# A change to a kernel

A Trainium2 kernel in raw Bass. Each change is traced through the code before it is run; then its result is given, and at the end why.

## The inputs

The reference program's inputs, by name, type and shape:

~~~text
x: float32 [16, 64, 512]
ctx_4096: float32 [16, 64, 512]
pos_BxS2: int32 [16, 64]
mask_BxSxS2_ik0: int32 [16, 64, 64]
L0_xattn_Wq: float32 [64, 64]
L0_xattn_bq: float32 [64]
L0_xattn_Wk: float32 [64, 64]
L0_xattn_bk: float32 [64]
L0_xattn_Wv: float32 [64, 64]
L0_xattn_bv: float32 [64]
L0_xattn_Wo: float32 [64, 64]
L0_xattn_bo: float32 [64]
L0_ffn_Wg: float32 [1376, 512]
L0_ffn_Wu: float32 [1376, 512]
L0_ffn_Wd: float32 [512, 1376]
L0_ffn_ag: float32 [1376]
L0_ffn_au: float32 [1376]
L0_ffn_ad: float32 [512]
L1_xattn_Wq: float32 [512, 4096]
L1_xattn_Wk: float32 [512, 1024]
L1_xattn_Wv: float32 [512, 1024]
L1_xattn_Wo: float32 [4096, 512]
L1_ffn_gate_w: float32 [512, 8]
L1_ffn_expert_w: float32 [8, 512, 512]
~~~

## The kernel

This version passes the check below. Parts that the changes do not touch are left out, as marked.

~~~python
from contextlib import ExitStack
import concourse.bass as bass
import numpy as np
from concourse import mybir
F32 = mybir.dt.float32
F32R = mybir.dt.float32r
I32 = mybir.dt.int32
U32 = mybir.dt.uint32
ALU = mybir.AluOpType
ACT = mybir.ActivationFunctionType
AX_X = mybir.AxisListType.X
P = 128
BATCH, SEQ, E = 16, 64, 512
TT = BATCH * SEQ // P
EC = E // P
EPS = 1e-5
WARM_UP = 7
WH, WD, WIN = 8, 8, 16
BLK = 16
KEYS = 2 * BLK
PAD = WIN // 2
UNIT_T = 128
UNITS_PER_TILE = E // UNIT_T
# ... lines 24 to 26 left out
GRP = HEADS // KVH
QC = GRP * HD
KVC = 2 * HD
MAX_POS, THETA = 512, 10000.0
MASKED = -1e9
EXPERTS = 8
# ... lines 33 to 40 stand in the diff
    c[:, C_ID:C_HM] = np.eye(P)
    c[:, C_HM:C_HH] = (p[:, None] % SEQ) // WD == np.arange(WH)
    c[:, C_HH:C_BAND] = (p[:, None] % (SEQ // 2)) // WD == np.arange(WH // 2)
    j, t = np.arange(KEYS), p % BLK
    inside = (j[None] >= t[:, None]) & (j[None] < t[:, None] + WIN)
    c[:, C_BAND:C_IOTA] = np.where(inside, 0.0, -1e30)
    e = np.arange(EXPERTS)
    c[:, C_IOTA:C_BASE] = e
# ... lines 49 to 55 stand in the diff
def rotary_table():
    inv = (1.0 / np.float32(THETA) ** (np.arange(0, HD, 2, dtype=np.float32) / np.float32(HD))).astype(np.float32)
    f = np.arange(MAX_POS, dtype=np.float32)[:, None] * inv[None]
    return np.concatenate([np.cos(f), np.cos(f), np.sin(f), -np.sin(f)], -1).astype(np.float32)
def live(n, total):
    return not isinstance(n, int) or 0 <= n < total
# ... lines 62 to 76 left out
def views(room, *sizes):
    ends = np.cumsum(sizes).tolist()
    return [room[:, end - size:end] for end, size in zip(ends, sizes)]
def allocator(nc, stack):
    def sb(name, shape, dt=F32):
        return stack.enter_context(nc.sbuf_tensor(name, shape, dt))
    def sem(name):
        return stack.enter_context(nc.semaphore(name))
    return sb, sem
def norm_stats(nc, vec, src, tiles, stats, mv, veps, sem_stats, sem_aggr, sem_veps, loaded=None):
# ... lines 87 to 95 left out
    nc.vector.tensor_scalar(veps[:, some], mv[:, some, 1], EPS, None, ALU.add).then_inc(sem_veps, 1)
class NormedRows:
# ... lines 98 to 101 left out
    def __init__(self, nc, sh, st, name, rows):
        sem = allocator(nc, st)[1]
        self.nc, self.sh = nc, sh
        self.stats, self.mv, self.veps, self.std, self.rstd, self.spare = sh.norm_buffers
        self.rows = rows
        (self.counted, self.aggregated, self.eps_added, self.rooted, self.inverted, self.normed, self.transposed,
         self.high_done, self.low_done) = (sem(name + x) for x in
# ... lines 109 to 122 left out
    def aggregate(self, vec, t, slot):
        one = slice(slot, slot + 1)
        self.nc.vector.bn_aggr(self.mv[:, slot, :], self.stats[:, slot, :]).then_inc(self.aggregated, 1)
        vec.wait_ge(self.aggregated, t + 1)
        self.nc.vector.tensor_scalar(self.veps[:, one], self.mv[:, one, 1], EPS, None, ALU.add).then_inc(self.eps_added, 1)
    def root(self, act, t, slot):
        one = slice(slot, slot + 1)
        act.wait_ge(self.eps_added, t + 1)
        self.nc.scalar.activation(self.std[:, one], self.veps[:, one], ACT.Sqrt).then_inc(self.rooted, 1)
    def normalise(self, vec, t, slot):
        one = slice(slot, slot + 1)
        vec.wait_ge(self.rooted, t + 1)
        self.nc.vector.reciprocal(self.rstd[:, one], self.std[:, one]).then_inc(self.inverted, 1)
        vec.wait_ge(self.inverted, t + 1)
        self.nc.vector.tensor_scalar(self.row(t, slot).unsqueeze(1), self.sh.X[:, bass.ds(t, 1), :], self.mv[:, one, 0],
                                     self.rstd[:, one], ALU.subtract, ALU.mult).then_inc(self.normed, 1)
# ... lines 139 to 146 left out
    def high(self, act, t, bank):
        act.wait_ge(self.transposed, t + 3)
        self.nc.scalar.activation(self.sh.NTh[:, :, t * P:(t + 1) * P], bank.rearrange("p (c n) -> p c n", c=EC),
                                  ACT.Copy).then_inc(self.high_done, 1)
# ... lines 151 to 184 left out
def window_attention(nc, sh, d, norm, ffn):
# ... lines 186 to 189 left out
    with ExitStack() as st:
        sb, sem = allocator(nc, st)
# ... lines 192 to 211 left out
        blank = sb("wa_blank", [P, E])
# ... lines 213 to 219 left out
        x_loaded, ctx_loaded = ([part for a, b in LOADS for part in [sem(f"wa_{x}{a}")] * (b - a)] for x in ("x", "ctx"))
# ... lines 221 to 223 left out
        S = {x: sem("wa_" + x) for x in names}
        with nc.Block() as block:
            @block.sync
            def _(sp):
                def load(dst, name, done, a, b):
                    sp.dma_start(dst[:, a:b, :], d[name][2 * a:2 * b, :, :].rearrange("(t b) s e -> (b s) t e", b=2)
                                 ).then_inc(done[a], 16)
                load(sh.X, "x", x_loaded, *LOADS[0])
                sp.dma_start(sh.const[:], d["consts"][:, :C_BASE]).then_inc(S["const_loaded"], 16)
# ... lines 233 to 235 left out
                load(sh.CTX, "ctx", ctx_loaded, *LOADS[0])
                load(sh.X, "x", x_loaded, *LOADS[1])
                load(sh.CTX, "ctx", ctx_loaded, *LOADS[1])
                sp.wait_ge(S["zeroed"], 2)
                sp.wait_ge(S["const_loaded"], 16)
# ... lines 241 to 248 stand in the diff
                for _ in range(WARM_UP):
                    nc.tensor.matmul(PJ, wT[:, 0, :], wT[:].rearrange("p a b -> p (a b)"), start=True, stop=True)
                pe.wait_ge(S["const_loaded"], 16)
                pe.wait_ge(S["loaded"], 128)
                for b2 in range(2):
# ... lines 254 to 259 left out
                def project_context(t, which, done):
                    ctx = sh.CTX[:, bass.ds(t, 1), :].rearrange("p a e -> p (a e)")
                    nc.tensor.matmul(PJ, wT[:, which, :], ctx, start=True, stop=True).then_inc(done, 1)
                def step(n, u, t):
                    q = u % 4
                    if live(t + 1, TT):
                        if q == 0:
                            if not isinstance(t, int) or t >= 0:
                                pe.wait_ge(S["v_ready"], t + 1)
                            if not isinstance(t, int) or t >= 2:
                                pe.wait_ge(norm.low_done, t - 1)
# ... lines 271 to 279 left out
                    if q == 3 and live(t - 2, TT - 1):
                        if live(t + 1, TT):
                            pe.wait_ge(S["v_ready"], t + 2)
                        else:
                            pe.wait_ge(norm.low_done, t - 1)
# ... lines 285 to 310 left out
                    if live(n, UNITS):
                        for g in range(2):
                            for i in range(4):
                                for b2 in range(2):
                                    rows = slice(b2 * SEQ, (b2 + 1) * SEQ)
# ... lines 316 to 338 left out
                    if live(m, UNITS):
                        for g in range(2):
                            for quarter in range(4):
                                for i in range(4):
                                    rows = slice(i * KEYS, (i + 1) * KEYS)
# ... lines 344 to 352 left out
            def _(vec):
                def statistics(k, tiles):
# ... lines 355 to 357 left out
                    nc.vector.reciprocal(rstd[:, some], std[:, some]).then_inc(S["rstd"], 1)
                    vec.wait_ge(S["rstd"], k)
                statistics(1, range(FIRST))
                vec.wait_ge(S["const_loaded"], 16)
# ... lines 362 to 367 left out
                def normalise(t, slot):
                    if not isinstance(t, int) or t >= 2:
                        vec.wait_ge(S["q_mm"], t - 1)
                    one = bass.ds(t, 1)
                    nc.vector.tensor_scalar(xn[:, slot:slot + 1, :], sh.X[:, one, :], mv[:, one, 0], rstd[:, one],
                                            ALU.subtract, ALU.mult).then_inc(S["normed"], 1)
                def add_bias(t, which, mm, dst, ready):
                    vec.wait_ge(S[mm], t + 1)
                    nc.vector.tensor_scalar(dst, PJ, bias[:, which:which + 1], None, ALU.add).then_inc(S[ready], 1)
# ... lines 377 to 379 left out
                def step(n, u, t):
# ... lines 381 to 387 left out
                    if live(m, UNITS):
                        vec.wait_ge(S["banded"], m + 1)
                        nc.vector.reduce_max(mx[:, w, :], sm[:, w, :, :], AX_X).then_inc(S["maxed"], 1)
# ... lines 391 to 403 left out
                    if q == 1 and live(t - 2, TT - 1):
                        norm.count(vec, t - 2, slot)
                        norm.await_count(vec, t - 2)
# ... lines 407 to 412 left out
                    if live(m, UNITS):
                        vec.wait_ge(S["exped"], m + 1)
                        nc.vector.reduce_sum(su[:, w, :], sm[:, w, :, :], AX_X).then_inc(S["summed"], 1)
                        vec.wait_ge(S["summed"], m + 1)
                        nc.vector.reciprocal(rc[:, w, :], su[:, w, :]).then_inc(S["recip"], 1)
# ... lines 418 to 433 left out
                    if live(m, UNITS):
# ... lines 435 to 437 left out
                        nc.vector.scalar_tensor_tensor(x, AO.rearrange("p (a e) -> p a e", a=1), bias[:, 3:4], x,
                                                       ALU.add, ALU.add).then_inc(S["x_added"], 1)
                    m = n - 4
                    if live(m, UNITS):
# ... lines 442 to 445 left out
                        for h in range(HH):
                            part = OH[:, :, h * 2 * BLK:(h + 1) * 2 * BLK]
                            if h == 0:
                                nc.vector.tensor_scalar(own, part, hh4[:, h:h + 1], None, ALU.mult).then_inc(S["selected"], 1)
                            else:
                                vec.wait_ge(S["selected"], (HH - 1) * m + h)
                                nc.vector.scalar_tensor_tensor(own, part, hh4[:, h:h + 1], own, ALU.mult,
                                                               ALU.add).then_inc(S["selected" if h < HH - 1 else "oh_copied"], 1)
# ... lines 454 to 460 left out
            def _(gp):
                nc.gpsimd.memset(wT[:], 0.0).then_inc(S["zeroed"], 1)
                nc.gpsimd.memset(blank[:], 0.0).then_inc(S["zeroed"], 1)
                nc.gpsimd.memset(ffn.agu, 0.0).then_inc(ffn.agu_zeroed, 1)
                for padded in (kp, vp):
                    nc.gpsimd.memset(padded[:, :, 0:PAD], 0.0).then_inc(S["padded"], 1)
                    nc.gpsimd.memset(padded[:, :, PAD + E:], 0.0).then_inc(S["padded"], 1)
                norm.give_credits(gp)
                gp.wait_ge(S["const_loaded"], 16)
                def step(n, u, t):
# ... lines 471 to 477 left out
                    if live(m, UNITS):
                        gp.wait_ge(S["recip"], m + 1)
                        s = sm[:, w, :, :]
                        nc.gpsimd.tensor_tensor(s, s, rc[:, w, :].unsqueeze(2).broadcast_to([P, 16, KEYS]),
                                                ALU.mult).then_inc(S["probs"], 1)
                    if live(n, UNITS):
                        gp.wait_ge(S["keyed"], n + 1)
                        s = sm[:, u % 4, :, :]
                        nc.gpsimd.tensor_tensor(s, s, band.unsqueeze(1).broadcast_to([P, 16, KEYS]),
                                                ALU.add).then_inc(S["banded"], 1)
                pipeline(gp, step, *STEPS)
            @block.scalar
            def _(act):
# ... lines 491 to 495 left out
                act.wait_ge(S["const_loaded"], 16)
                def step(n, u, t):
# ... lines 498 to 502 left out
                    if live(m, UNITS):
# ... lines 504 to 506 left out
                        nc.scalar.activation(vt[:, (u - 3) % 2, :, :].rearrange("p g x -> p (g x)"), VT,
                                             ACT.Copy).then_inc(S["vt_copied"], 1)
# ... lines 509 to 524 left out
                    if isinstance(n, int) and c < TT:
                        act.wait_ge(S["ct_tr"], c + 1)
                        nc.scalar.activation(sh.CTh[:, :, c * P:(c + 1) * P], CT[c % 2].rearrange("p (c n) -> p c n", c=EC),
                                             ACT.Copy).then_inc(S["ct_hi"], 1)
# ... lines 529 to 532 left out
class GatedInputs:
    SIZE = 7 * E + 2 * IT
    def __init__(self, nc, st, room, d):
        sem = allocator(nc, st)[1]
# ... lines 537 to 541 left out
        self.loaded = [sem("ff_loaded0"), sem("ff_loaded1")]
        self.agu_zeroed, self.scales = sem("ff_agu_zeroed"), sem("ff_scales")
    def load(self, sp, i, slot):
        w, done = width(i), self.loaded[slot]
        rows = bass.ds(i * P, w)
        sp.dma_start(self.graw[:w, slot, :], self.d["L0_Wg"][rows, :]).then_inc(done, 16)
# ... lines 548 to 561 left out
def gated_ffn(nc, sh, d, norm, ffn, next_norm, cross, spent):
    HALF = TT * P // 2
    STEPS = (0, 4, 10, IT + 2, 2, 2)
    with ExitStack() as st:
        sb, sem = allocator(nc, st)
# ... lines 567 to 577 left out
        T = [sh.PS[:, 0, :], sh.PS[:, 1, :]]
        G, U = sh.PS[:, 2, :], sh.PS[:, 3, :]
        D = sh.PS[:, 4:8, :]
        names = ("columns d_scaled g_tr u_tr d_tr g_hi u_hi d_hi g_split u_split d_split "
                 "g_mm u_mm silu gated h_hi h_split d_mm added").split()
        S = {x: sem("ff_" + x) for x in names}
# ... lines 584 to 807 left out
class CrossInputs:
    SPLITS = {10: (0, 1), 11: (2,), 12: (3,)}
    def __init__(self, nc, sh, st, d):
        sb, sem = allocator(nc, st)
        self.nc, self.sh, self.d = nc, sh, d
        self.raw = sb("ca_raw", [P, 2, QC])
# ... lines 814 to 884 left out
def cross_attention(nc, sh, d, norm, next_norm, cross):
# ... lines 886 to 889 left out
    with ExitStack() as st:
        sb, sem = allocator(nc, st)
        ident = sh.const[:, C_ID:C_HM]
        raw, kvraw, wq, cap, cosT, sinT = cross.raw, cross.kvraw, cross.wq, cross.cap, cross.cosT, cross.sinT
# ... lines 894 to 911 left out
        S = {x: sem("ca_" + x) for x in names}
# ... lines 913 to 923 left out
        with nc.Block() as block:
            @block.sync
            def _(sp):
# ... lines 927 to 938 left out
                for p in range(EC):
                    sp.wait_ge(S["w_split"], 8 * KVH - 1 + p)
                    sp.dma_start(raw[:, p % 2, :], d["experts"][0, p * P:(p + 1) * P, :]).then_inc(cross.raw_loaded[p % 2], 16)
# ... lines 942 to 952 left out
            def _(pe):
                def step(n, u, g):
                    past = not isinstance(n, int)
                    t, j = u % TT, u % 2
                    if live(n, UNITS):
# ... lines 958 to 969 left out
                        if not past and j == 0 and n < TT:
                            pe.wait_ge(norm.low_done, n + 3)
# ... lines 972 to 980 left out
                    rows, tiles, banks = rows_due(n)
# ... lines 982 to 1019 left out
                    if live(m, UNITS):
# ... lines 1021 to 1023 left out
                        for b2 in range(2):
                            rows = slice(b2 * SEQ, (b2 + 1) * SEQ)
# ... lines 1026 to 1030 left out
            def _(act):
# ... lines 1032 to 1038 left out
                def step(n, u, g):
                    past = not isinstance(n, int)
                    rows, tiles, banks = rows_due(n)
# ... lines 1042 to 1055 left out
                    if live(n, UNITS):
# ... lines 1057 to 1062 left out
                        nc.scalar.activation(V[:, u % 4, :], KV[:, HD:], ACT.Copy).then_inc(S["kv_copied"], 1)
                    m = n - 3
                    if live(m, UNITS):
# ... lines 1066 to 1068 left out
                        nc.scalar.activation(pT, PP, ACT.Copy).then_inc(S["pp_copied"], 1)
# ... lines 1070 to 1091 left out
            def _(vec):
                norm.await_credits(vec)
# ... lines 1094 to 1096 left out
                def step(n, u, g):
                    past = not isinstance(n, int)
                    t, j = u % TT, u % 2
                    rows, tiles, banks = rows_due(n)
                    if tiles:
                        if n == UNITS:
                            rows.await_credits(vec)
# ... lines 1104 to 1108 left out
                    if live(m, UNITS):
                        vec.wait_ge(S["exped"], m + 1)
                        nc.vector.reduce_sum(su[:, w, :], sm[:, w, :, :], AX_X).then_inc(S["summed"], 1)
                        vec.wait_ge(S["summed"], m + 1)
                        nc.vector.reciprocal(rc[:, w, :], su[:, w, :]).then_inc(S["recip"], 1)
# ... lines 1114 to 1122 left out
                    if live(m, UNITS):
                        vec.wait_ge(S["o_mm"], m + 1)
                        x = sh.X[:, (t - 5) % TT, :]
                        nc.vector.tensor_tensor(x, x, O, ALU.add).then_inc(S["added"], 1)
# ... lines 1127 to 1143 left out
                    if live(m, UNITS):
# ... lines 1145 to 1148 left out
                        nc.vector.scalar_tensor_tensor(
                            s.rearrange("p (h b) k -> p h (b k)", h=2), SC.rearrange("p (h k) -> p h k", h=2), HD ** -0.5,
                            cap[:, (t - 2) % TT, :].unsqueeze(1).broadcast_to([P, 2, P]),
                            ALU.mult, ALU.min).then_inc(S["capped"], 1)
                        vec.wait_ge(S["capped"], m + 1)
                        nc.vector.reduce_max(mx[:, w, :], s, AX_X).then_inc(S["maxed"], 1)
# ... lines 1155 to 1158 left out
            def _(gp):
# ... lines 1160 to 1175 left out
                def step(n, u, g):
# ... lines 1177 to 1179 left out
                    if live(m, UNITS):
                        gp.wait_ge(S["recip"], m + 1)
                        s = sm[:, w, :, :]
                        nc.gpsimd.tensor_tensor(s, s, rc[:, w, :].unsqueeze(2).broadcast_to([P, 4, SEQ]),
                                                ALU.mult).then_inc(S["probs"], 1)
                    if past or n != 0:
                        weights_low(n, u, g)
                    if live(n, UNITS):
# ... lines 1188 to 1191 left out
                        if not past and n == 2:
                            gp.wait_ge(norm.transposed, TT + 2)
                        parts = [x[:, 0:2 * PAIR].rearrange("p (m b q) -> p m b q", m=2, b=4) for x in (xc, xs)]
                        last = nc.gpsimd.tensor_tensor(qT[:, slot, j, :, :].rearrange("p b (m q) -> p m b q", m=2),
                                                       *parts, ALU.add)
                        if j == 1:
                            last = nc.gpsimd.tensor_tensor(kT[:, slot, :], xc[:, 2 * PAIR:], xs[:, 2 * PAIR:], ALU.add)
                        last.then_inc(S["roped"], 1)
                    m, w = n - 2, u % 2
                    if live(m, UNITS):
                        gp.wait_ge(S["maxed"], m + 1)
                        s = sm[:, w, :, :]
                        nc.gpsimd.tensor_tensor(s, s, mx[:, w, :].unsqueeze(2).broadcast_to([P, 4, SEQ]),
# ... lines 1205 to 1207 left out
                        weights_low(n, u, g)
                for p in range(EC):
                    gp.wait_ge(S["kv_hi"], p + 1)
                    low(split_source(p - EC, p - EC + 2 * TT, 0)[0]).then_inc(S["kv_split"], 1)
                first_wo_low(range(2))
                pipeline(gp, step, 0, *STEPS[1:])
# ... lines 1214 to 1226 stand in the diff
        xr, yr = (x.rearrange("p (a e) -> p a e", e=E) for x in views(sh.room, XR * E, YR * E))
        lg = sb("rf_lg", [P, TT, EXPERTS])
        top = sb("rf_top", [P, TT, EXPERTS])
        at = sb("rf_at", [P, TT, EXPERTS], U32)
        atf = sb("rf_atf", [P, TT, 2])
        pick = sb("rf_pick", [P, TT, 2, EXPERTS])
        both = sb("rf_both", [P, TT, EXPERTS])
        sofar = sb("rf_sofar", [P, EXPERTS])
        rank = sb("rf_rank", [P, TT, EXPERTS])
# ... lines 1236 to 1242 stand in the diff
        over = sb("rf_over", [P, EXPERTS, EXPERTS])
        tiles_of, ends = sb("rf_tiles_of", [P, EXPERTS]), sb("rf_ends", [P, EXPERTS])
        upsum = sb("rf_upsum", [P, EXPERTS, EXPERTS])
        passed = sb("rf_passed", [P, SLOT_TILES, EXPERTS - 1])
        before = sb("rf_before", [P, SLOT_TILES, EXPERTS - 1])
        expert, ahead, row = (sb("rf_" + x, [P, SLOT_TILES]) for x in ("expert", "ahead", "row"))
        in_ring = sb("rf_in_ring", [P, SLOT_TILES])
        plan_f = sb("rf_plan_f", [P, 3, SLOT_TILES])
        plan = sb("rf_plan", [P, 3, SLOT_TILES], I32)
        free_f = sb("rf_free_f", [P, EXPERTS])
        free_at = sb("rf_free_at", [P, EXPERTS], I32)
        T = [sh.PS[:, 0, :], sh.PS[:, 1, :]]
        LG, RK = ([sh.PS[:, first + step, 0:TT * EXPERTS].rearrange("p (t e) -> p t e", e=EXPERTS) for step in (0, 2)]
                  for first in (2, 3))
        TOTAL = sh.PS[:, 6, 0:EXPERTS]
# ... lines 1258 to 1264 stand in the diff
        S = {x: sem("rf_" + x) for x in names}
        with nc.Block() as block:
            @block.sync
            def _(sp):
                sp.dma_start(table[:], d["consts"][:, C_BASE:C_END]).then_inc(S["table_loaded"], 16)
                for k in range(EC, CHUNKS):
                    if k >= EC + RAW:
                        sp.wait_ge(S["w_split"], k - RAW + 1)
# ... lines 1273 to 1282 stand in the diff
                return 16 * ((k - EC) // RAW + 1)
            @block.tensor
            def _(pe):
                def logits(tiles):
                    for t in tiles:
# ... lines 1288 to 1292 left out
                def ranks(tiles):
                    some = slice(tiles[0], tiles[-1] + 1)
                    pe.wait_ge(S["merged"], some.stop if tiles is EARLY else TT + 1)
                    nc.tensor.matmul(RK[tiles is LATE][:, some, :], tri, both[:, some, :], start=True, stop=False)
                    if tiles is LATE:
                        nc.tensor.matmul(RK[tiles is LATE][:, some, :], one, sofar[:].unsqueeze(1).broadcast_to([P, len(tiles), EXPERTS]),
# ... lines 1299 to 1308 left out
                pe.wait_ge(norm.low_done, TT + 1)
# ... lines 1310 to 1314 left out
                def turn(j):
                    pe.wait_ge(row_loaded[j % XR], 16 * (j // XR + 1))
# ... lines 1317 to 1321 left out
                pe.wait_ge(S["planned"], 1)
                turn(0)
                for j in range(SLOT_TILES):
# ... lines 1325 to 1329 left out
                    if j >= 4:
                        pe.wait_ge(S["y_copied"], j - 3)
                    pe.wait_ge(S["w_split"], need)
                    place_of = slice(j % TT * P, (j % TT + 1) * P)
                    for c in range(EC):
                        hi, lo = (W[:, bass.ds(at_ring, 1), part, c, :].rearrange("p a n -> p (a n)") for part in range(2))
                        last = mm3(nc, D[:, j % 4, :], sh.NTh[:, c, place_of], sh.NTl[:, c, place_of], hi, lo,
                                   c == 0, c == EC - 1)
                    last.then_inc(S["d_mm"], 1)
            @block.scalar
            def _(act):
                def expert_high(e):
                    for p in range(EC):
                        k = e * EC + p
                        act.wait_ge(raw_loaded[k % RAW], raw_turn(k))
                        nc.scalar.activation(W[:, place(e), 0, p, :], raw[:, k % RAW, :], ACT.Copy).then_inc(S["w_hi"], 1)
                def fetch(j):
                    act.wait_ge(S["planned"], 1)
                    if j >= XR:
                        act.wait_ge(S["x_tr"], j - XR + 1)
# ... lines 1350 to 1355 stand in the diff
                    norm.root(act, t, t % 2)
                for t in LATE:
                    norm.high(act, t, T[t % 2])
                for e in (1, 2, 3):
                    expert_high(e)
                act.wait_ge(S["weighed"], 1)
                nc.scalar.activation(e2[:], e2[:], ACT.Exp).then_inc(S["weighed"], 1)
                act.wait_ge(S["scattered"], 32 * TT)
                for j in range(XR):
                    fetch(j)
                for j in range(SLOT_TILES):
                    act.wait_ge(S["x_tr"], j + 1)
                    if j >= TT:
                        act.wait_ge(S["d_mm"], j - TT + 2)
                    nc.scalar.activation(sh.NTh[:, :, j % TT * P:(j % TT + 1) * P], T[j % 2].rearrange("p (c n) -> p c n", c=EC),
# ... lines 1371 to 1379 stand in the diff
                def expert_low(e):
                    for p in range(EC):
                        k = e * EC + p
                        gp.wait_ge(S["w_hi"], k - EC + 1)
                        nc.gpsimd.tensor_tensor(W[:, place(e), 1, p, :], raw[:, k % RAW, :], W[:, place(e), 0, p, :].bitcast(F32),
                                                ALU.subtract).then_inc(S["w_split"], 1)
                def scatter(tiles):
                    gp.wait_ge(S["slot_ready"], 1 if tiles is EARLY else 2)
                    for t in tiles:
                        for k in range(2):
                            gp.indirect_dma_start(d["slots"], bass.IndirectOffsetOnAxis(ap=slot[:, t, k:k + 1], axis=0),
                                                  norm.rows[t], None).then_inc(S["scattered"], 16)
                nc.gpsimd.memset(spare[:, 0:1], 0.0).then_inc(S["w_split"], EC)
                nc.gpsimd.memset(spare[:, 1:2], 0.0).then_inc(S["d_mm"], 1)
# ... lines 1394 to 1398 left out
                for e in range(RING, EXPERTS):
                    gp.wait_ge(S["planned"], 1)
                    done = gp.value_load(free_at[0:1, e - RING:e - RING + 1], min_val=1, max_val=SLOT_TILES + 1)
                    gp.wait_ge(S["d_mm"], done)
                    gp.sem_inc(S["planned"])
                    for p in range(EC):
                        k = e * EC + p
# ... lines 1406 to 1421 stand in the diff
                    some = slice(tiles[0], tiles[-1] + 1)
                    n = len(tiles)
                    vec.wait_ge(S["lg_mm"], some.stop)
                    nc.vector.tensor_copy(lg[:, some, :], LG[tiles is LATE][:, some, :]).then_inc(S["chain"], 1)
                    vec.wait_ge(S["chain"], counted + 1)
# ... lines 1427 to 1432 left out
                    nc.vector.tensor_copy(atf[:, some, :], at[:, some, 0:2]).then_inc(S["chain"], 1)
                    vec.wait_ge(S["chain"], counted + 2)
                    nc.vector.tensor_tensor(pick[:, some], iota.unsqueeze(1).unsqueeze(1).broadcast_to([P, n, 2, EXPERTS]),
                                            atf[:, some, :].unsqueeze(3).broadcast_to([P, n, 2, EXPERTS]),
                                            ALU.is_equal).then_inc(S["chain"], 1)
                    vec.wait_ge(S["chain"], counted + 3)
                    nc.vector.tensor_tensor(both[:, some, :], pick[:, some, 0, :], pick[:, some, 1, :], ALU.add
                                            ).then_inc(S["merged"], n)
                def give_slots(tiles, counted, turn):
# ... lines 1442 to 1444 left out
                    nc.vector.tensor_tensor(rank[:, some, :], RK[tiles is LATE][:, some, :], base.unsqueeze(1).broadcast_to([P, n, EXPERTS]),
                                            ALU.add).then_inc(S["chain"], 1)
# ... lines 1447 to 1451 left out
                    nc.vector.reduce_sum(slotf[:, some, :], placed[:, some], AX_X).then_inc(S["chain"], 1)
                    vec.wait_ge(S["chain"], counted + 3)
                    nc.vector.tensor_copy(slot[:, some, :], slotf[:, some, :]).then_inc(S["slot_ready"], 1)
# ... lines 1455 to 1458 left out
                nc.vector.reduce_sum(sofar[:], both[:, 0:TT - 2, :].rearrange("p t e -> p e t"), AX_X).then_inc(S["merged"], 1)
# ... lines 1460 to 1464 left out
                nc.vector.tensor_tensor(e2[:], top[:, :, 1], top[:, :, 0], ALU.subtract).then_inc(S["weighed"], 1)
# ... lines 1466 to 1470 left out
                nc.vector.tensor_tensor(over[:], tall(TOTAL, EXPERTS), wide(step_row, EXPERTS), ALU.is_gt).then_inc(S["chain"], 1)
                vec.wait_ge(S["chain"], 13)
                nc.vector.reduce_sum(tiles_of[:], over[:], AX_X).then_inc(S["chain"], 1)
                vec.wait_ge(S["chain"], 14)
                nc.vector.tensor_tensor(upsum[:], upto, wide(tiles_of[:], EXPERTS), ALU.mult).then_inc(S["chain"], 1)
                vec.wait_ge(S["chain"], 15)
                nc.vector.reduce_sum(ends[:], upsum[:], AX_X).then_inc(S["chain"], 1)
# ... lines 1478 to 1480 left out
                nc.vector.tensor_scalar(free_f[:], ends[:], 1.0, None, ALU.add).then_inc(S["chain"], 1)
                vec.wait_ge(S["chain"], 18)
                nc.vector.tensor_tensor(before[:], passed[:], wide(tiles_of[:, 0:EXPERTS - 1], SLOT_TILES), ALU.mult
                                        ).then_inc(S["chain"], 1)
                nc.vector.reduce_sum(expert[:], passed[:], AX_X).then_inc(S["chain"], 1)
                nc.vector.tensor_copy(free_at[:], free_f[:]).then_inc(S["chain"], 1)
                vec.wait_ge(S["chain"], 21)
                nc.vector.reduce_sum(ahead[:], before[:], AX_X).then_inc(S["chain"], 1)
                nc.vector.tensor_scalar(in_ring[:], expert[:], float(RING), -float(RING), ALU.is_ge, ALU.mult).then_inc(S["chain"], 1)
                nc.vector.tensor_scalar(plan_f[:, 1, :], expert[:], float(EC), float(EC), ALU.mult, ALU.add).then_inc(S["chain"], 1)
                vec.wait_ge(S["chain"], 24)
                nc.vector.tensor_tensor(plan_f[:, 0, :], expert[:], in_ring[:], ALU.add).then_inc(S["chain"], 1)
                nc.vector.tensor_tensor(row[:], tile_no, ahead[:], ALU.subtract).then_inc(S["chain"], 1)
                vec.wait_ge(S["chain"], 26)
                nc.vector.tensor_scalar(row[:], row[:], float(P), None, ALU.mult).then_inc(S["chain"], 1)
                vec.wait_ge(S["chain"], 27)
                nc.vector.scalar_tensor_tensor(plan_f[:, 2, :], expert[:], float(CAP), row[:], ALU.mult, ALU.add
                                               ).then_inc(S["chain"], 1)
                vec.wait_ge(S["chain"], 28)
                nc.vector.tensor_scalar(plan_f[:, 2, :], plan_f[:, 2, :], float(EXPERTS * CAP - P), None, ALU.min
                                        ).then_inc(S["chain"], 1)
# ... lines 1502 to 1549 stand in the diff
        sh = Shared()
        sh.X = st.enter_context(nc.sbuf_tensor("X", [P, TT, E], F32))
        sh.const = st.enter_context(nc.sbuf_tensor("const", [P, C_BASE], F32))
        sh.PS = st.enter_context(nc.psum_tensor("PS", [P, 8, 512], F32))
        sh.NTh, sh.NTl, sh.CTh, sh.CTl = (
            st.enter_context(nc.sbuf_tensor(x, [P, EC, TT * P], F32R)) for x in ("NTh", "NTl", "CTh", "CTl"))
        d["slots"], d["outs"] = (nc.dram_tensor(x, (rows, E), F32).ap()
                                 for x, rows in (("slots", EXPERTS * CAP), ("outs", SLOT_TILES * P)))
        sh.norm_buffers = NormedRows.buffers(allocator(nc, st)[0])
        sh.qT = st.enter_context(nc.sbuf_tensor("qT", [P, 4 * E], F32))
        norm1, norm2 = (NormedRows(nc, sh, st, name, views(sh.qT, E, E, E, E)[2:]) for name in ("n1", "n2"))
        sh.room = st.enter_context(nc.sbuf_tensor("room", [P, GatedInputs.SIZE], F32))
        ffn = GatedInputs(nc, st, sh.room, d)
        with nc.sbuf_tensor("CTX", [P, TT, E], F32) as sh.CTX:
            spent = window_attention(nc, sh, d, norm1, ffn)
        sh.W = st.enter_context(nc.sbuf_tensor("W", [P, RING, 2, EC, E], F32R))
        cross = CrossInputs(nc, sh, st, d)
        q_rows = views(sh.qT, E, E, E, E)
        norm3 = NormedRows(nc, sh, st, "n3", q_rows[:2] + views(cross.cosT, E, E) + views(cross.sinT, E, E) + q_rows[2:])
# ... lines 1569 to 1593 left out
~~~

## The check

Each version is built for the chip and then run in the instruction-level simulator with its race detector on. The run must end, and the outputs must be finite and agree with the reference within bounds. A version can fail by a data race, a semaphore race, a deadlock, NaN or inf, wrong values, a read of memory that it has not written, or a refusal by the build. The simulator fills memory that was never written with NaN and refuses most reads of bytes that still belong to an earlier tile.

## Change 1, to the kernel above

~~~diff
--- before.py
+++ after.py
@@ -33,8 +33,9 @@
 CAP = BATCH * SEQ
 SLOT_TILES = 2 * CAP // P + EXPERTS - 1
 RING = 4
-(C_ID, C_HM, C_HH, C_BAND, C_IOTA, C_BASE, C_STEP, C_LE, C_TILE, C_TRI, C_ONE, C_END) = np.cumsum(
-    [0, P, WH, WH // 2, KEYS, EXPERTS, EXPERTS, EXPERTS, EXPERTS * EXPERTS, SLOT_TILES, P, P]).tolist()
+YR = 3
+(C_ID, C_HM, C_HH, C_BAND, C_IOTA, C_BASE, C_STEP, C_LE, C_TILE, C_TURN, C_TRI, C_ONE, C_END) = np.cumsum(
+    [0, P, WH, WH // 2, KEYS, EXPERTS, EXPERTS, EXPERTS, EXPERTS * EXPERTS, SLOT_TILES, SLOT_TILES + 1, P, P]).tolist()
 def shape_constants():
     c = np.zeros((P, C_END), np.float32)
     p = np.arange(P)
@@ -49,7 +50,8 @@
     c[:, C_BASE:C_STEP] = CAP * e
     c[:, C_STEP:C_LE] = P * e
     c[:, C_LE:C_TILE] = (e[None] <= e[:, None]).reshape(-1)
-    c[:, C_TILE:C_TRI] = np.arange(SLOT_TILES)
+    c[:, C_TILE:C_TURN] = np.arange(SLOT_TILES)
+    c[:, C_TURN:C_TRI] = np.arange(SLOT_TILES + 1).reshape(-1, YR).T.reshape(-1)
     c[:, C_TRI:C_ONE] = p[:, None] < p[None]
     c[:, C_ONE:C_END] = 1.0
     return c
@@ -241,8 +243,10 @@
                 for e in range(EXPERTS):
                     sp.dma_start(d["slots"][e * CAP:(e + 1) * CAP, :].rearrange("(a p) e -> p a e", p=P),
                                  blank[:].unsqueeze(1).broadcast_to([P, CAP // P, E])).then_inc(S["const_loaded"], 16)
+                sp.dma_start(d["outs"].rearrange("(a p) e -> p a e", p=P),
+                             blank[:].unsqueeze(1).broadcast_to([P, SLOT_TILES, E])).then_inc(S["const_loaded"], 16)
                 ffn.first_loads(sp)
-                sp.wait_ge(S["const_loaded"], 16 + 16 * EXPERTS)
+                sp.wait_ge(S["const_loaded"], 32 + 16 * EXPERTS)
             @block.tensor
             def _(pe):
                 pe.wait_ge(S["zeroed"], 1)
@@ -1214,13 +1218,15 @@
 def routed_ffn(nc, sh, d, norm, cross):
     EARLY, LATE = range(TT - 2), range(TT - 2, TT)
     CHUNKS = EXPERTS * EC
-    XR, YR, RAW = 3, 3, 4
+    XR, RAW = 3, 4
+    HELD = TT + RAW
     with ExitStack() as st:
         sb, sem = allocator(nc, st)
         W, gw = sh.W, cross.gw
         iota = sh.const[:, C_IOTA:C_BASE]
         table = sb("rf_table", [P, C_END - C_BASE])
-        base, step_row, upto, tile_no, tri, one = views(table, EXPERTS, EXPERTS, EXPERTS * EXPERTS, SLOT_TILES, P, P)
+        base, step_row, upto, tile_no, turn_no, tri, one = views(
+            table, EXPERTS, EXPERTS, EXPERTS * EXPERTS, SLOT_TILES, SLOT_TILES + 1, P, P)
         upto = upto.rearrange("p (a b) -> p a b", a=EXPERTS)
         ident = sh.const[:, C_ID:C_HM]
         raw = sb("rf_raw", [P, RAW, E])
@@ -1236,7 +1242,14 @@
         placed = sb("rf_place", [P, TT, 2, EXPERTS])
         slotf = sb("rf_slotf", [P, TT, 2])
         slot = sb("rf_slot", [P, TT, 2], I32)
-        out_slot = sb("rf_out_slot", [P, TT, 2], I32)
+        ordered = sb("rf_ordered", [P, 2, TT])
+        out_slot = sb("rf_out_slot", [P, 2, TT], I32)
+        low_first = sb("rf_low_first", [P, 2, TT])
+        part_wt = sb("rf_part_wt", [P, 2, 2, TT])
+        use_wt = sb("rf_use_wt", [P, 2, TT])
+        sooner = sb("rf_sooner", [P, 2, SLOT_TILES + 1])
+        stores_f = sb("rf_stores_f", [P, 2 * YR])
+        stores = sb("rf_stores", [P, 2 * YR], I32)
         spare = sb("rf_spare", [P, 2])
         e2, s2 = sb("rf_e2", [P, TT]), sb("rf_s2", [P, TT])
         wt = sb("rf_wt", [P, 2, TT])
@@ -1258,7 +1271,8 @@
         D = sh.PS[:, 4:8, :]
         raw_loaded = [sem(f"rf_raw{x}") for x in range(RAW)]
         row_loaded = [sem(f"rf_row{x}") for x in range(XR)]
-        fetched = [sem(f"rf_fetched{x}") for x in range(RAW)]
+        fetched = [sem(f"rf_fetched{x}") for x in range(HELD)]
+        held = norm.rows + [raw[:, x, :] for x in range(RAW)]
         kept = [sem(f"rf_kept{x}") for x in range(YR)]
         names = ("lg_mm found merged rank_mm slot_ready scattered chain weighed planned w_hi w_split x_tr x_hi x_lo d_mm "
                  "y_copied stored combined table_loaded").split()
@@ -1273,10 +1287,12 @@
                     e, p = k // EC, k % EC
                     sp.dma_start(raw[:, k % RAW, :], d["experts"][e, p * P:(p + 1) * P, :]).then_inc(raw_loaded[k % RAW], 16)
                 for t in range(TT):
-                    sp.wait_ge(S["combined"], 2 * t + 2)
+                    sp.wait_ge(S["combined"], TT + t + 1)
                     sp.dma_start(d["out"][2 * t:2 * t + 2, :, :].rearrange("b s e -> (b s) e"),
                                  sh.X[:, t, :]).then_inc(S["stored"], 16)
                 sp.wait_ge(S["stored"], 16 * TT)
+                for x in range(YR):
+                    sp.wait_ge(kept[x], 16 * ((SLOT_TILES - 1 - x) // YR + 1))
             def place(e):
                 return e % RING
             def raw_turn(k):
@@ -1350,6 +1366,10 @@
                     start = act.value_load(plan[0:1, 2, j:j + 1], min_val=0, max_val=EXPERTS * CAP - P)
                     act.dma_start(xr[:, j % XR, :], d["slots"][bass.ds(start, P), :]).then_inc(row_loaded[j % XR], 16)
                 def keep(j):
+                    act.wait_ge(S["d_mm"], j + 2)
+                    if j >= YR:
+                        act.wait_ge(kept[j % YR], 16 * (j // YR))
+                    nc.scalar.activation(yr[:, j % YR, :], D[:, j % 4, :], ACT.Copy).then_inc(S["y_copied"], 1)
                     act.wait_ge(S["y_copied"], j + 1)
                     act.dma_start(d["outs"][j * P:(j + 1) * P, :], yr[:, j % YR, :]).then_inc(kept[j % YR], 16)
                 for t in LATE:
@@ -1371,9 +1391,8 @@
                                          ACT.Copy).then_inc(S["x_hi"], 1)
                     if j + XR < SLOT_TILES:
                         fetch(j + XR)
-                    if j >= 2:
-                        keep(j - 2)
-                keep(SLOT_TILES - 2)
+                    if j >= 1:
+                        keep(j - 1)
                 keep(SLOT_TILES - 1)
             @block.gpsimd
             def _(gp):
@@ -1406,16 +1425,18 @@
                         gp.wait_ge(raw_loaded[k % RAW], raw_turn(k))
                         nc.gpsimd.tensor_copy(W[:, place(e), 0, p, :], raw[:, k % RAW, :]).then_inc(S["w_hi"], 1)
                     expert_low(e)
-                for j in range(SLOT_TILES - YR, SLOT_TILES):
-                    gp.wait_ge(kept[j % YR], 16 * (j // YR + 1))
                 gp.wait_ge(S["slot_ready"], 3)
-                for t in range(TT):
-                    for k in range(2):
-                        n = 2 * t + k
-                        if n >= RAW:
-                            gp.wait_ge(S["combined"], n - RAW + 1)
-                        gp.indirect_dma_start(raw[:, n % RAW, :], None, d["outs"],
-                                              bass.IndirectOffsetOnAxis(ap=out_slot[:, t, k:k + 1], axis=0)).then_inc(fetched[n % RAW], 16)
+                for k in range(2):
+                    for x in range(YR):
+                        done = gp.value_load(stores[0:1, YR * k + x:YR * k + x + 1], min_val=16, max_val=16 * (SLOT_TILES // YR + 1))
+                        gp.wait_ge(kept[x], done)
+                        gp.sem_inc(S["planned"])
+                    for t in range(TT):
+                        n = k * TT + t
+                        if n >= HELD:
+                            gp.wait_ge(S["combined"], n - HELD + 1)
+                        gp.indirect_dma_start(held[n % HELD], None, d["outs"],
+                                              bass.IndirectOffsetOnAxis(ap=out_slot[:, k, t:t + 1], axis=0)).then_inc(fetched[n % HELD], 16)
             @block.vector
             def _(vec):
                 def choose(tiles, counted, found):
@@ -1502,48 +1523,63 @@
                 vec.wait_ge(S["chain"], 29)
                 nc.vector.tensor_copy(plan[:], plan_f[:]).then_inc(S["planned"], 1)
                 def compact_slots():
+                    nc.vector.tensor_tensor(sooner[:], turn_no.unsqueeze(1).broadcast_to([P, 2, SLOT_TILES + 1]),
+                                            ends[:, EXPERTS - 2:].unsqueeze(2).broadcast_to([P, 2, SLOT_TILES + 1]), ALU.is_lt
+                                            ).then_inc(S["chain"], 1)
+                    vec.wait_ge(S["chain"], 30)
+                    nc.vector.reduce_sum(stores_f[:], sooner[:].rearrange("p a (x i) -> p (a x) i", x=YR), AX_X).then_inc(S["chain"], 1)
                     nc.vector.tensor_tensor(ends[:], ends[:], tiles_of[:], ALU.subtract).then_inc(S["chain"], 1)
-                    vec.wait_ge(S["chain"], 30)
+                    vec.wait_ge(S["chain"], 32)
+                    nc.vector.tensor_scalar(stores_f[:], stores_f[:], 16.0, None, ALU.mult).then_inc(S["chain"], 1)
                     nc.vector.scalar_tensor_tensor(ends[:], ends[:], float(P), base, ALU.mult, ALU.subtract).then_inc(S["chain"], 1)
-                    vec.wait_ge(S["chain"], 31)
+                    vec.wait_ge(S["chain"], 34)
+                    nc.vector.tensor_copy(stores[:], stores_f[:]).then_inc(S["chain"], 1)
                     nc.vector.tensor_tensor(rank[:], rank[:], wide(ends[:], TT), ALU.add).then_inc(S["chain"], 1)
-                    vec.wait_ge(S["chain"], 32)
+                    vec.wait_ge(S["chain"], 36)
                     nc.vector.tensor_tensor(placed[:], pick[:], rank[:].unsqueeze(2).broadcast_to([P, TT, 2, EXPERTS]), ALU.mult
                                             ).then_inc(S["chain"], 1)
-                    vec.wait_ge(S["chain"], 33)
+                    vec.wait_ge(S["chain"], 37)
                     nc.vector.reduce_sum(slotf[:], placed[:], AX_X).then_inc(S["chain"], 1)
-                    vec.wait_ge(S["chain"], 34)
-                    nc.vector.tensor_copy(out_slot[:], slotf[:]).then_inc(S["slot_ready"], 1)
-                def copy_out(j):
-                    vec.wait_ge(S["d_mm"], j + 2)
-                    if j >= YR:
-                        vec.wait_ge(kept[j % YR], 16 * (j // YR))
-                    nc.vector.tensor_copy(yr[:, j % YR, :], D[:, j % 4, :]).then_inc(S["y_copied"], 1)
+                    vec.wait_ge(S["chain"], 38)
+                    nc.vector.tensor_tensor(ordered[:, 0, :], slotf[:, :, 0], slotf[:, :, 1], ALU.min).then_inc(S["chain"], 1)
+                    nc.vector.tensor_tensor(ordered[:, 1, :], slotf[:, :, 0], slotf[:, :, 1], ALU.max).then_inc(S["chain"], 1)
+                    nc.vector.tensor_tensor(low_first[:, 0, :], slotf[:, :, 0], slotf[:, :, 1], ALU.is_lt).then_inc(S["chain"], 1)
+                    nc.vector.tensor_tensor(low_first[:, 1, :], slotf[:, :, 0], slotf[:, :, 1], ALU.is_gt).then_inc(S["chain"], 1)
+                    vec.wait_ge(S["chain"], 42)
+                    nc.vector.tensor_copy(out_slot[:], ordered[:]).then_inc(S["slot_ready"], 1)
+                def weigh():
+                    vec.wait_ge(S["weighed"], 2)
+                    nc.vector.tensor_scalar(s2[:], e2[:], 1.0, None, ALU.add).then_inc(S["chain"], 1)
+                    vec.wait_ge(S["chain"], 43)
+                    nc.vector.reciprocal(wt[:, 0, :], s2[:]).then_inc(S["chain"], 1)
+                    vec.wait_ge(S["chain"], 44)
+                    nc.vector.tensor_tensor(wt[:, 1, :], e2[:], wt[:, 0, :], ALU.mult).then_inc(S["chain"], 1)
+                    vec.wait_ge(S["chain"], 45)
+                    nc.vector.tensor_tensor(part_wt[:, 0], low_first[:], wt[:, 0:1, :].broadcast_to([P, 2, TT]), ALU.mult
+                                            ).then_inc(S["chain"], 1)
+                    for k in range(2):
+                        nc.vector.tensor_tensor(part_wt[:, 1, k, :], low_first[:, 1 - k, :], wt[:, 1, :], ALU.mult
+                                                ).then_inc(S["chain"], 1)
+                    vec.wait_ge(S["chain"], 48)
+                    nc.vector.tensor_tensor(use_wt[:], part_wt[:, 0], part_wt[:, 1], ALU.add).then_inc(S["chain"], 1)
                 for j in range(SLOT_TILES):
                     vec.wait_ge(S["x_hi"], j + 1)
                     tok = slice(j % TT * P, (j % TT + 1) * P)
                     nc.vector.tensor_tensor(sh.NTl[:, :, tok], T[j % 2].rearrange("p (c n) -> p c n", c=EC),
                                             sh.NTh[:, :, tok].bitcast(F32), ALU.subtract).then_inc(S["x_lo"], 1)
-                    if j:
-                        copy_out(j - 1)
                     if j == 3:
                         compact_slots()
-                copy_out(SLOT_TILES - 1)
-                vec.wait_ge(S["weighed"], 2)
-                nc.vector.tensor_scalar(s2[:], e2[:], 1.0, None, ALU.add).then_inc(S["chain"], 1)
-                vec.wait_ge(S["chain"], 35)
-                nc.vector.reciprocal(wt[:, 0, :], s2[:]).then_inc(S["chain"], 1)
-                vec.wait_ge(S["chain"], 36)
-                nc.vector.tensor_tensor(wt[:, 1, :], e2[:], wt[:, 0, :], ALU.mult).then_inc(S["chain"], 1)
-                vec.wait_ge(S["chain"], 37)
-                for t in range(TT):
-                    x = sh.X[:, t, :]
-                    for k in range(2):
-                        n = 2 * t + k
-                        vec.wait_ge(fetched[n % RAW], 16 * (n // RAW + 1))
+                    if j == 4:
+                        weigh()
+                vec.wait_ge(S["chain"], 49)
+                for k in range(2):
+                    for t in range(TT):
+                        n = k * TT + t
+                        x = sh.X[:, t, :]
+                        vec.wait_ge(fetched[n % HELD], 16 * (n // HELD + 1))
                         if k:
-                            vec.wait_ge(S["combined"], n)
-                        nc.vector.scalar_tensor_tensor(x, raw[:, n % RAW, :], wt[:, k, t:t + 1], x, ALU.mult, ALU.add
+                            vec.wait_ge(S["combined"], t + 1)
+                        nc.vector.scalar_tensor_tensor(x, held[n % HELD], use_wt[:, k, t:t + 1], x, ALU.mult, ALU.add
                                                        ).then_inc(S["combined"], 1)
 def two_layers_kernel(nc, d):
     with ExitStack() as st:
~~~

### Trace

1. Hunks in order.
- Constants: `YR = 3` becomes global; `C_TURN` adds `SLOT_TILES + 1` columns.
- `shape_constants` fills `C_TURN:C_TRI`.
- `window_attention`, SP: a DMA zeroes `d["outs"]` from `blank` on `const_loaded`; the final wait becomes `32 + 16 * EXPERTS`.
- `routed_ffn`: `HELD = TT + RAW`, view `turn_no`; new small tiles; `out_slot` becomes `[P, 2, TT]`.
- `fetched` has `HELD` semaphores; `held = norm.rows + raw` slices.
- SP waits `combined >= TT + t + 1`, then on `kept` at the end.
- `keep(j)` on ACT now copies `D[:, j % 4]` to `yr` and is called at lag 1.
- POOL gathers k-major, behind loaded waits on `kept[x]`.
- DVE: `sooner`, `stores`, `ordered`, `low_first`, `weigh()`; `copy_out` is removed; the combine is k-major.

2. Constants. TT = 8, CAP = 1024, SLOT_TILES = 16 + 7 = 23, HELD = 12. 24 turns reshape to (8, 3); transposed, row x holds x, x+3, …, x+21. The `views` sizes follow the `C_` order, and the table load `C_BASE:C_END` covers `turn_no`. `norm3` has 2 + 2 + 2 + 2 = 8 rows, so `held` has 12 entries, matching `fetched`.

3. `const_loaded`. SP waits `zeroed >= 2` (wT, `blank`) and `const_loaded >= 16` before any zeroing DMA is issued, so the value 16 can only come from the constants load. Total: 16 + 8·16 + 16 = 160 = 32 + 128. The last wait takes every increment. 128 × 23 descriptors over 16 engines is 184 each, far under the limit.

4. Chain count. Before `compact_slots` the chain stands at 29, and `wait_ge(chain, 29)` covers the reduce that wrote `ends`. `sooner` 30; wait 30; 31, 32; wait 32; 33, 34; wait 34; 35, 36; wait 36; 37; wait; 38; wait; 39 to 42; wait 42; `out_slot`. The overwrite of `ends` follows wait 30, which closes the read by `sooner`. `weigh`: 43, 44, 45, then 46 to 48, wait 48, 49, final wait 49. Each wait equals the full count issued so far. `stores` (35) is covered by wait 36, ahead of `slot_ready` reaching 3.

5. ACT `keep(j)` against PE: a cycle? `d_mm` starts with a credit of 1, so `d_mm >= j + 2` means tile j is done. In trip j ACT does x_hi(j), fetch(j+3), keep(j−1). Tile j−1 on PE needs x_lo(j−1), which follows x_hi(j−1), and `y_copied >= j - 4`, given by keep(j−5) in trip j−4. If PE runs turn(j+1) first it needs fetch(j+1), issued in trip j−2. The removed `copy_out` waits (`d_mm >= j + 2`, `kept >= 16 * (j // YR)`) both reappear in `keep`. j = 3: `kept[0] >= 16`, store 0; j = 22: `kept[1] >= 112`, store 19. D is banks 4 to 7, one per tile, and PE's `y_copied >= j - 3` guards reuse; ScalarE may read PSUM. The DVE waits inside `turn` are left out. No cycle is visible in the printed lines.

6. SP's final waits: x = 0: 16·(22//3+1) = 128, 8 stores; x = 1: 128, 8 stores; x = 2: 16·(20//3+1) = 112, 7 stores. All are reachable and full.

7. Values in `stores`. `ends[:, 6:]` gives ends[6] and ends[7], the running tile totals through experts 6 and 7. `stores[3k + x]` = 16 × the count of turns ≡ x mod 3 below that total. With ends[7] = 23: 128, 128, 112, within `max_val` = 16·8 = 128. ends[6] ≥ 8, since expert 7 holds at most 1024 rows, so each count is at least 2. The waits are reachable.

8. Which rows does a gather need? Compact slots rise with the expert index, so `min` belongs to the lower expert, at most 6, whose tiles lie below ends[6]; `max` lies below ends[7]. The indexed rows have landed: each `kept[x]` has one store in flight, because keep(j) waits for store j−3. The weights follow: `use_wt[0] = lt·wt0 + gt·wt1`, `use_wt[1] = gt·wt0 + lt·wt1`. The two slots differ, so exactly one flag is 1. The arithmetic agrees with the old combine.

9. Destinations. n = 0..7 write `norm.rows[t]`, last read by the scatters; ACT waits `scattered >= 32 * TT` before its first fetch, and every store POOL waits on comes after that. n = 8..11 write `raw[:, 0..3]`, last read by POOL's own `expert_low(7)`. Its completion shows on `w_split`; PE waits on it for any tile of expert 7, and such a tile lies below ends[7], so the k = 1 `kept` waits carry the order when expert 7 is used. n = 12..15 wait `combined >= n - 11`. DVE waits `fetched[n % 12] >= 16·(n//12+1)`: 16, then 32 for n ≥ 12. SP's `combined >= 9 + t` covers n = 8 + t. These orders close.

10. Source of the gathers. The removed block was `for j in range(SLOT_TILES - YR, SLOT_TILES): gp.wait_ge(kept[j % YR], ...)`, that is 112, 128, 128 for j = 20, 21, 22: all 23 stores finished before any gather. Now the k = 0 gathers wait only for stores below ends[6]. Their source operand is the whole `d["outs"]`, while ACT still has `act.dma_start(d["outs"][j * P:(j + 1) * P, :], ...)` to issue for j ≥ ends[6]. With about 256 rows per expert, ends[6] is near 14 to 21, so at least two stores remain. Is store j ≥ ends[6] ordered with gather n = 0..7? POOL does not wait for it, and ACT's `keep` waits only on `d_mm`, `kept` and `y_copied`, none of which a gather raises. The two DMAs are unordered; the Trainium skill, "DMA: Bandwidth & Descriptors", states that only a completion-semaphore wait orders a reading DMA with a writing one. For k = 1 the same holds for filler tiles from ends[7] to 22 whenever ends[7] < 23.

11. Do they share bytes? By step 8 the rows picked by `out_slot[:, k, t:t + 1]` are disjoint from the pending tiles. The operand as written, however, names all 2944 rows, and no slice narrows it. The new zeroing of `outs` removes the unwritten rows inside that operand, but orders nothing. Whether an indirect read counts as its operand or as its indexed rows, the Trainium skill does not say. The scatters of the passing code have a whole-tensor destination too, but they pit indirect writes against each other, not a gather against a plain store.

12. Weighing. Counts, shapes, engines and values close in steps 2 to 9; growth in SBUF is under 1 KiB per partition. An order that is lost is that of step 10: gathers declared over all of `d["outs"]` overlap in time with stores into it, on every schedule in the sense that no semaphore links them. If only indexed rows count, the loaded `gp.wait_ge(kept[x], done)` closes it and the version passes; a secondary risk is a complaint about those loaded waits or the extra `planned` increments. Since the indexed rows are provably complete and disjoint from the pending stores, no two accesses touch the same bytes unordered, and the forecast is a pass, with the gather from `d["outs"]` the riskiest access and `gp.wait_ge(kept[x], done)` the line that closes it.

Verdict before the run: it passes the check (chance of passing: 62 in 100).

### Result

The version passed the check. It also gave the right result on a Trainium2 chip.

## Why change 1 passed

A near version failed with a semaphore race:

~~~text
SemaphoreRace: The program ends on core 0 but no engine of the core is ordered after these semaphore increments. Wait for each on core 0 before the program ends (a plain Pool drain also waits for Pool's own DMAs):
  semaphore $247 rf_kept0: Activation (I-11975) (incremented it to 128)
  semaphore $248 rf_kept1: Activation (I-11980) (incremented it to 128)
  semaphore $249 rf_kept2: Activation (I-11967) (incremented it to 112)
~~~

From that version to this one:

~~~diff
--- before.py
+++ after.py
@@ -1292,4 +1292,6 @@
                                  sh.X[:, t, :]).then_inc(S["stored"], 16)
                 sp.wait_ge(S["stored"], 16 * TT)
+                for x in range(YR):
+                    sp.wait_ge(kept[x], 16 * ((SLOT_TILES - 1 - x) // YR + 1))
             def place(e):
                 return e % RING
~~~

The change deletes POOL's loop `for j in range(SLOT_TILES - YR, SLOT_TILES): gp.wait_ge(kept[j % YR], ...)`, which took the full counts. The loaded waits that replace it, `gp.wait_ge(kept[x], done)`, reach only the stores below the last entry of `ends`, and ACT's own `kept` waits stop one store short on each semaphore (112, 112, 96). When fewer than 23 tiles are occupied, nothing there waits for the last filler stores.

SP's closing `sp.wait_ge(kept[x], 16 * ((SLOT_TILES - 1 - x) // YR + 1))` closes this with 128, 128, 112. The near version lacks it, and its message names exactly those increments: `rf_kept0` to 128, `rf_kept1` to 128, `rf_kept2` to 112, likely from `keep`'s stores of tiles 21, 22 and 20. The rule comes from the message: before the program ends, some engine of the core must be ordered after every DMA's completion increment.

The gathers from `d["outs"]` hold because `ordered` sends the lower expert's slot to k = 0 and the higher to k = 1, and `stores` counts the tiles each pass can index. The Trainium skill, "DMA: Bandwidth & Descriptors", states that only the full completion count orders a reading DMA after a writing one. The pass fits a detector that counts indexed rows, though it does not prove it; the chip run is separate evidence.

The trace in hindsight. Steps 7, 8 and 12 gave the forecast; step 6 held the deciding lines and counted 128, 128, 112, but never named what those waits close.

Step 11 is right that the scatters do not pit a gather against a plain store: the passing kernel's gathers ran after all stores, so no such overlap existed there. Step 10's "near 14 to 21" and "at least two stores remain" are guesses about the inputs.

Step 5 rested on left-out lines (`turn`), and step 9 left the case of an unused expert 7 open. The result settles step 12's worry about loaded waits and extra `planned` increments for these inputs, and step 11's doubt as far as a pass can.

To carry over. When a change replaces fixed waits on DMA completion semaphores with data-dependent ones, check that some engine still waits for each semaphore's full final count before the program ends.
